# A change to a kernel

A Trainium2 kernel in raw Bass. Each change is traced through the code before it is run; then its result is given, and at the end why.

## The inputs

From the reference program:

~~~python
kernel_name = 'mk_cond_seq_d2_seqx_r2_4d7d4a'
~~~

The reference program's inputs, by name, type and shape:

~~~text
x: float32 [8, 1024, 512]
cond_2048: float32 [8, 1024]
itok_S_0_1023: int32 [1024]
mask_BxSx1_fk1: float32 [8, 1024, 1]
L0_cond_ln_w: float32 [512]
L0_cond_ln_b: float32 [512]
L0_cond_Wq: float32 [512, 512]
L0_cond_bq: float32 [512]
L0_cond_Wk: float32 [512, 512]
L0_cond_bk: float32 [512]
L0_cond_Wv: float32 [512, 512]
L0_cond_bv: float32 [512]
L0_cond_W_emb: float32 [1024, 1024]
L0_cond_b_emb: float32 [1024]
L0_cond_ln2_w: float32 [512]
L0_cond_ln2_b: float32 [512]
L0_cond_W_out: float32 [512, 512]
L0_cond_b_out: float32 [512]
L1_cond_W_ada: float32 [1024, 1536]
L1_cond_b_ada: float32 [1536]
L1_cond_gamma: float32 [512]
L1_cond_beta: float32 [512]
L1_cond_W_in: float32 [512, 2048]
L1_cond_conv_w: float32 [1024, 1, 4]
L1_cond_conv_b: float32 [1024]
L1_cond_W_xp: float32 [1024, 96]
L1_cond_W_dt: float32 [64, 1024]
L1_cond_b_dt: float32 [1024]
L1_cond_A_log: float32 [1024, 16]
L1_cond_D_param: float32 [1024]
L1_cond_W_out: float32 [1024, 512]
~~~

## The kernel

This version passes the check below. Parts that the changes do not touch are left out, as marked.

~~~python
import itertools
from contextlib import ExitStack
import concourse.bass as bass
from concourse import mybir
F32 = mybir.dt.float32
I32 = mybir.dt.int32
ALU = mybir.AluOpType
ACT = mybir.ActivationFunctionType
AX = mybir.AxisListType
P = 128
BATCH, SEQ, DIM = 8, 1024, 512
HEADS = 8
HEAD = DIM // HEADS
EMB = 1024
INNER, STATE, RANK, TAPS = 1024, 16, 64, 4
# ... lines 16 to 18 left out
KI = INNER // P
KE = EMB // P
NT = SEQ // P
CHUNK = 512
CT = CHUNK // P
CHUNKS = SEQ // CHUNK
XD = RANK + 2 * STATE
DMA = 16
VECTORS = [("L0_cond_ln_w", KD), ("L0_cond_ln_b", KD), ("L0_cond_bk", KD), ("L0_cond_ln2_w", KD), ("L0_cond_ln2_b", KD),
           ("L0_cond_b_emb", 2 * KD), ("L1_cond_b_ada", 2 * KD), ("L1_cond_gamma", KD), ("L1_cond_beta", KD),
           ("L1_cond_conv_b", KI), ("L1_cond_b_dt", KI), ("L1_cond_D_param", KI)]
COLUMN = {name: sum(n for _, n in VECTORS[:i]) for i, (name, _) in enumerate(VECTORS)}
# ... lines 31 to 39 left out
MM_RING, TR_RING = 4, 4
K_BEHIND_Q = ((), (), (), (), (), (0, 1), (2, 3), (4, 5, 6, 7))
RING = 4
UNITS = 2 * STATE
BLOCKS = 4 * UNITS
# ... lines 45 to 59 stand in the diff
XD_AT = 78
# ... lines 61 to 67 stand in the diff
LAST_Y_AT = (76, 78, 80, 82, 9, 13, 17, 20)
LAST_OUT_HALF_AT = (96, 102, 108)
ROWS_SPLIT = ((0, 1), (2,), (3,))
# ... lines 71 to 88 left out
        self.it, self.rows, self.par, self.slot, self.base, self.uses, self.ring = it, rows, par, slot, base, uses, ring
def batch_places():
    places = [Place(b, b, b % 2, 2 * b, 0, {}, 3) for b in range(BATCH)]
    count = itertools.count()
# ... lines 93 to 98 left out
        prev, more = b > 0, b < BATCH - 1
# ... lines 100 to 135 left out
def in_order(*stages):
    order = [(stage, i) for stage, n in stages for i in range(n)]
    return {use: n for n, use in enumerate(order)}
CHUNK_ORDER = in_order(("h", KD), ("xm", KI), ("xd", 1), ("C", 1), ("dt", KI), ("init", KI), ("z", KI), ("y", KI), ("out", CT))
assert len(CHUNK_ORDER) % 2 == 0 and len(W_TILES) % 2 == 0
# ... lines 141 to 149 stand in the diff
def mm_use(b, stage):
    if isinstance(b, int) and b == 0:
        return MM_FIRST[stage]
# ... lines 153 to 159 left out
def cond_mamba_kernel(nc, a):
# ... lines 161 to 168 left out
    g.b_dram = scratch("b_rows", [BATCH * CHUNKS, STATE, CHUNK])
    with ExitStack() as whole:
        def sb(name, shape, dt=F32):
            return whole.enter_context(nc.sbuf_tensor(name, shape, dt))
        g.banks = [whole.enter_context(nc.psum_tensor(f"bank{i}", [P, 512], F32)) for i in range(8)]
        g.ident = sb("ident", [P, P])
        g.cols = sb("cols", [P, VROWS])
        g.mod_l1 = sb("mod_l1", [P, BATCH, 2 * KD])
        g.decay = sb("decay", [P, KI, STATE])
# ... lines 178 to 210 left out
def column(g, name, k):
    return g.cols[:, COLUMN[name] + k:COLUMN[name] + k + 1]
def moments(nc, src, raw, mv, var, stats, aggr, var_ready, n, apart):
# ... lines 214 to 220 left out
    nc.vector.tensor_scalar(var[:, :], mv[:, :, 1], EPS, None, ALU.add).then_inc(var_ready, 1)
def normed(nc, src, mv, rs, ready):
    for t in range(NT):
        nc.vector.tensor_scalar(src[:, t, :], src[:, t, :], mv[:, t, 0:1], rs[:, t:t + 1], ALU.subtract, ALU.mult).then_inc(ready, 1)
def vector_wide(g, name, n):
    return g.cols[:, COLUMN[name]:COLUMN[name] + n].unsqueeze(2).to_broadcast([P, n, BATCH])
def rows_product(nc, g, bank, w):
    for k in range(KE):
        last = nc.tensor.matmul(g.banks[bank][0:BATCH, :], g.cond_t[:, k, :], w[:, k, :], start=(k == 0), stop=(k == KE - 1))
    return last
def rows_turned(nc, g, bank, rows):
    for m in range(2 * KD):
        last = nc.tensor.transpose(g.banks[bank][:, m * BATCH:(m + 1) * BATCH], rows[:, m * P:(m + 1) * P], g.ident[0:BATCH, 0:BATCH])
# ... lines 234 to 237 left out
def modulation(nc, g, out, rows, scale, shift, w, b, done, n):
    out = out.rearrange("p b i -> p i b")
    nc.vector.scalar_tensor_tensor(out[:, 0:KD, :], rows[:, scale:scale + KD, :], 1.0, vector_wide(g, w, KD), ALU.add, ALU.mult).then_inc(done, 1)
    nc.vector.scalar_tensor_tensor(out[:, KD:2 * KD, :], rows[:, scale:scale + KD, :], 1.0, vector_wide(g, b, KD), ALU.add, ALU.mult).then_inc(done, 1)
    nc.vector.wait_ge(done, n + 2)
    nc.vector.tensor_tensor(out[:, KD:2 * KD, :], out[:, KD:2 * KD, :], rows[:, shift:shift + KD, :], ALU.add).then_inc(done, 1)
# ... lines 244 to 249 left out
def rows_moments(nc, g, it, apart):
# ... lines 251 to 258 left out
    nc.vector.tensor_scalar(g.var[:, :], g.mv[:, :, 1], EPS, None, ALU.add).then_inc(g.var_ready, 1)
def rows_shift(nc, g, it):
    need(nc.vector, g.rs_ready, it + 1)
    nc.vector.scalar_tensor_tensor(g.shift[:, :], g.mv[:, :, 0], -1.0, g.rs[:, :], ALU.mult, ALU.mult).then_inc(g.shift_ready, 1)
def rows_normed_by_act(nc, g, n, it):
    need(nc.scalar, g.shift_ready, n)
    for t in range(CT):
        nc.scalar.activation(g.rows[:, t, :], g.rows[:, t, :], ACT.Identity, scale=g.rs[:, t:t + 1], bias=g.shift[:, t:t + 1]).then_inc(g.normed, 1)
def rows_normed(nc, g, it):
    need(nc.vector, g.rs_ready, it + 1)
    for t in range(CT):
        nc.vector.tensor_scalar(g.rows[:, t, :], g.rows[:, t, :], g.mv[:, t, 0:1], g.rs[:, t:t + 1], ALU.subtract, ALU.mult).then_inc(g.normed, 1)
def prologue(nc, a, g):
    banks, ident, cols = g.banks, g.ident, g.cols
    with ExitStack() as ctx:
        def sb(name, shape, dt=F32):
            return ctx.enter_context(nc.sbuf_tensor(name, shape, dt))
# ... lines 276 to 338 left out
        def _(pool):
            nc.gpsimd.memset(ident[:, :], 0.0).then_inc(ident_zero, 1)
# ... lines 341 to 348 left out
        def _(pe):
            pe.wait_ge(ident_ready, 1)
            pe.wait_ge(rows_loaded, (len(VECTORS) + 1) * DMA)
            nc.tensor.transpose(banks[0][:, 0:VROWS], rows[:, :], ident[0:VROWS, 0:VROWS]).then_inc(turned, 1)
            nc.tensor.transpose(banks[1][:, 0:BATCH * NT], mask_in[:, :], ident[0:BATCH * NT, 0:BATCH * NT]).then_inc(turned, 1)
            pe.wait_ge(silu_ready, 1)
            for k in range(KE):
                last = nc.tensor.transpose(banks[2][:, k * BATCH:(k + 1) * BATCH], cond_silu[:, k * P:(k + 1) * P],
                                           ident[0:BATCH, 0:BATCH])
            last.then_inc(turned, 1)
            pe.wait_ge(wide_ready, 1)
            pe.wait_ge(qkv_loaded, 3 * DMA)
            for bank, n in ((3, "q"), (4, "v")):
                for k in range(KD):
                    last = nc.tensor.matmul(banks[bank][:, :], ln_b_wide[:, k, :], g.w_qkv[n][:, k, :], start=(k == 0), stop=(k == KD - 1))
            for i in range(KD):
                for k in range(KD):
                    last = nc.tensor.matmul(banks[5][:, i:i + 1], g.w_qkv["k"][:, k, i * P:(i + 1) * P], column(g, "L0_cond_ln_b", k),
                                            start=(k == 0), stop=(k == KD - 1))
            last.then_inc(bias_ready, 1)
# ... lines 369 to 375 left out
        def _(dve):
# ... lines 377 to 386 left out
            nc.vector.tensor_scalar(g.decay[:, :, :], a_exp[:, :, :], -1.0, None, ALU.mult).then_inc(folded, 1)
# ... lines 388 to 390 left out
            nc.vector.tensor_tensor(g.q_bias[:, :], banks[3][:, :], g.q_bias[:, :], ALU.add).then_inc(folded, 1)
            nc.vector.tensor_tensor(g.v_bias[:, :], banks[4][:, :], g.v_bias[:, :], ALU.add).then_inc(folded, 1)
            nc.vector.tensor_tensor(g.k_bias[:, :], banks[5][:, 0:KD], cols[:, COLUMN["L0_cond_bk"]:COLUMN["L0_cond_bk"] + KD], ALU.add).then_inc(folded, 1)
            for n in "qkv":
                for k in range(KD):
                    last = nc.vector.tensor_scalar(g.w_qkv[n][:, k, :], g.w_qkv[n][:, k, :], column(g, "L0_cond_ln_w", k), None, ALU.mult)
# ... lines 397 to 407 left out
def layer0(nc, a, g):
    banks, ident = g.banks, g.ident
# ... lines 410 to 413 left out
    with ExitStack() as ctx:
        def sb(name, shape):
            return ctx.enter_context(nc.sbuf_tensor(name, shape, F32))
# ... lines 417 to 534 left out
        def _(pe):
            def product(use, stationary, moving, blocks):
# ... lines 537 to 539 left out
                for k in range(blocks):
                    last = nc.tensor.matmul(out[:, :], stationary(k), moving(k), start=(k == 0), stop=(k == blocks - 1))
                last.then_inc(mm_ready, 1)
            def turn(n, at, sources):
                need(pe, tr_empty, n + at - (TR_RING - 1))
                out = banks[MM_RING + at % TR_RING]
                for j, source in enumerate(sources):
                    last = nc.tensor.transpose(out[:, j * P:(j + 1) * P], source, ident[:, :])
                last.then_inc(tr_ready, 1)
            def body(b, prev, cur, more):
# ... lines 550 to 555 left out
                if prev:
# ... lines 557 to 559 left out
                    for t in range(NT):
                        need(pe, mm_empty, n + t - (MM_RING - 1))
                        for i in range(KD):
                            last = nc.tensor.matmul(banks[t % MM_RING][:, i * P:(i + 1) * P], q_t[:, i, t * P:(t + 1) * P], g.att[:, i, :],
                                                    start=True, stop=True)
                        last.then_inc(mm_ready, 1)
# ... lines 566 to 601 left out
                if cur:
# ... lines 603 to 614 left out
                    for i in range(KD):
                        for t in range(NT):
                            last = nc.tensor.matmul(banks[3][:, i * P:(i + 1) * P], k_exp[:, t, i * P:(i + 1) * P], values[:, t, i * P:(i + 1) * P],
                                                    start=(t == 0), stop=(t == NT - 1))
                    last.then_inc(kv_ready, 1)
# ... lines 620 to 664 left out
        def _(pool):
            def add_out_bias(stores):
                need(pool, res_loaded, DMA * stores)
                for t in range(NT):
                    nc.gpsimd.tensor_tensor(res[:, t, :], res[:, t, :], g.out_bias[:, :], ALU.add).then_inc(res_ready, 1)
            def body(b, prev, cur, more):
# ... lines 671 to 684 left out
                if cur:
                    for t in range(NT):
                        need(pool, q_top_ready, NT * b + t + 1)
                        heads = qy[:, t, :].rearrange("p (h d) -> p h d", h=HEADS)
                        nc.gpsimd.tensor_tensor(heads, heads, q_top[:, t, :].unsqueeze(2).to_broadcast([P, HEADS, HEAD]), ALU.add).then_inc(q_shifted, 1)
# ... lines 690 to 693 left out
        def _(dve):
            def body(b, prev, cur, more):
# ... lines 696 to 704 left out
                if prev:
                    n = mm_use(b, "y")
                    need(dve, q_inv_ready, b)
                    for t in range(NT):
                        need(dve, mm_ready, n + t + 1)
                        nc.vector.tensor_tensor(qy[:, t, :].rearrange("p (h d) -> p h d", h=HEADS),
                                                banks[t % MM_RING][:, :].rearrange("p (h d) -> p h d", h=HEADS),
                                                q_inv[:, t, :].unsqueeze(2).to_broadcast([P, HEADS, HEAD]), ALU.mult).then_inc(mm_empty, 1)
                    need(dve, mm_empty, n + NT)
                    moments(nc, qy, y_raw, y_mv, y_var, y_stats, y_aggr, y_var_ready, b - 1, started)
                if cur:
                    need(dve, mask_loaded, DMA * (b + 1))
                    nc.vector.tensor_scalar(mask_add[:, :], mask_add[:, :], 1.0, MASKED, ALU.subtract, ALU.mult).then_inc(mask_ready, 1)
                    need(dve, mask_ready, b + 1)
                    n = mm_use(b, "K")
                    for i in range(KD):
                        for half in range(2):
                            need(dve, mm_ready, n + 2 * i + half + 1)
                            nc.vector.scalar_tensor_tensor(k_t[:, i, half * 512:(half + 1) * 512], banks[(2 * i + half) % MM_RING][:, :], g.k_bias[:, i:i + 1],
                                                           mask_add[:, half * 512:(half + 1) * 512], ALU.add, ALU.add).then_inc(mm_empty, 1)
# ... lines 725 to 729 left out
                if not cur:
# ... lines 731 to 737 left out
                    nc.vector.tensor_tensor(gate, banks[3][0:BATCH, :], gate_bias, ALU.add).then_inc(ada_folded, 1)
                    dve.wait_ge(ada_folded, 5)
                    rows_normed(nc, g, 0)
                if cur:
                    n = mm_use(b, "V")
                    for t in range(NT):
                        need(dve, mm_ready, n + t + 1)
                        nc.vector.tensor_tensor(values[:, t, :], banks[t % MM_RING][:, :], g.v_bias[:, :], ALU.add).then_inc(mm_empty, 1)
# ... lines 746 to 748 left out
                if cur:
                    n = mm_use(b, "Q")
                    for t in range(NT):
                        need(dve, mm_ready, n + t + 1)
                        nc.vector.tensor_tensor(qy[:, t, :], banks[t % MM_RING][:, :], g.q_bias[:, :], ALU.add).then_inc(mm_empty, 1)
# ... lines 754 to 761 left out
                if prev and rows_kept(b - 1):
                    n = mm_use(b, "W")
                    for t in range(ROWS_KEPT):
                        need(dve, mm_ready, n + t + 1)
                        need(dve, res_ready, NT * (b - 1) + t + 1)
                        nc.vector.tensor_tensor(res[:, t, :], banks[t % MM_RING][:, :], res[:, t, :], ALU.add).then_inc(mm_empty, 1)
                if cur:
                    for t in range(NT):
                        need(dve, q_exp_ready, NT * b + t + 1)
                        nc.vector.tensor_reduce(q_sum[:, t, :], qy[:, t, :].rearrange("p (h d) -> p h d", h=HEADS), AX.X, ALU.add).then_inc(q_summed, 1)
# ... lines 772 to 775 left out
                    for h in range(2):
                        at = slice(h * HEAD, (h + 1) * HEAD)
                        nc.vector.tensor_tensor(g.att[at, :, at], banks[3][at, :].rearrange("p (i d) -> p i d", i=KD)[:, :, at],
                                                k_inv[at, :].unsqueeze(2).to_broadcast([HEAD, KD, HEAD]), ALU.mult).then_inc(att_ready, 1)
            nc.vector.memset(k_sum[:, :], 0.0).then_inc(started, 1)
            iterations(dve, body)
def layer1(nc, a, g):
    banks, ident = g.banks, g.ident
# ... lines 784 to 788 left out
    with ExitStack() as ctx:
        def sb(name, shape):
            return ctx.enter_context(nc.sbuf_tensor(name, shape, F32))
        def sem(name):
            return ctx.enter_context(nc.semaphore(name))
        w_xp = sb("w_xp", [P, KI, XD])
# ... lines 795 to 801 stand in the diff
        zs = sb("zs", [P, KI, CHUNK])
        dt = sb("dt", [P, 2, 4, CHUNK])
        acc = sb("acc", [P, 2, CT, 512])
# ... lines 805 to 811 stand in the diff
        w_part = sb("w_part", [P, 2, 2, DIM])
        mod_cur = sb("mod1_cur", [P, 2 * KD])
        halo = sb("halo", [P, KI, TAPS - 1])
        carry = h_in[:, 0, 0, :].rearrange("p (j s) -> p j s", j=KI)
        state_banks, decay_banks, work_banks = banks[0:2], banks[3:6], [banks[6], banks[7], banks[2]]
        weights_loaded, w_y_loaded, d_ready = sem("weights1_loaded"), sem("w_y_loaded"), sem("d_ready")
# ... lines 818 to 830 left out
        da_ready, inputs_ready, scanned, turned, summed, carried = (sem(n) for n in ("da_ready", "inputs_ready", "scanned", "turned1", "summed", "carried"))
        state_scaled, state_pooled = sem("state_scaled"), sem("state_pooled")
        h_loaded = [sem(f"h_loaded{i}") for i in range(W_RING)]
# ... lines 834 to 858 left out
            return slots[:, (place.slot + jg) % SLOTS, :, :]
        def x_row(place, j):
            return slots[:, (place.slot + j // 4) % SLOTS, j % 4, :]
# ... lines 862 to 868 stand in the diff
            return PLACES[w // NT], w % NT
        w_first = Place(0, 0, 0, 0, 0, {("W", w): w for w in range(len(W_TILES))}, 2)
        def w_landed(eng, b, t):
# ... lines 872 to 893 left out
        def _(sp):
            def load_h(w, before):
# ... lines 896 to 898 left out
                sp.dma_start(h_in[:, w % W_RING, :, :], g.h_dram[b, t].rearrange("p (k c) -> p k c", c=P)).then_inc(h_loaded[w % W_RING], DMA)
            def load_next_h(w):
                if w < len(W_TILES):
                    place, i = w_place(w - W_RING)
# ... lines 903 to 920 left out
            def store_b(place):
                apart(sp, *read_by(place, "xd", 0))
                sp.dma_start(g.b_dram[bass.ds(place.it, 1)].rearrange("o s t -> (o s) t"), xd[RANK:RANK + STATE, :]).then_inc(b_stored, DMA)
# ... lines 924 to 1002 left out
            def turn(b):
                place, prev, more = PLACES[b], b > 0, b < BATCH - 1
                for s in range(UNITS):
# ... lines 1006 to 1026 left out
                    if s == 18 and not more:
                        sp.wait_ge(inputs_ready, UNITS * b + STATE)
# ... lines 1029 to 1034 left out
            def first_chunk():
# ... lines 1036 to 1040 left out
                for w in range(W_RING):
# ... lines 1042 to 1058 left out
            def both_chunks():
                for w in range(len(W_TILES)):
                    load_h(w, filled_by(w_first, "W", w - W_RING) if w >= W_RING else None)
# ... lines 1062 to 1066 left out
                def body(b):
                    for c in range(CHUNKS):
# ... lines 1069 to 1073 left out
                        for s in range(STATE):
# ... lines 1075 to 1083 left out
                load_w_y()
                batches(sp, body)
            last_rows = slots[:, 1:SLOTS, :, :].rearrange("p s r n -> p (s r) n")
# ... lines 1087 to 1093 stand in the diff
                for t in range(CT):
                    last = nc.tensor.transpose(out[:, t * P:(t + 1) * P], g.rows[:, t, i * P:(i + 1) * P], ident[:, :])
                last.then_inc(fills(place, "h", i), 1)
            def project_in(place, stage, m, ks, loads):
# ... lines 1098 to 1103 left out
                for k in ks:
                    last = nc.tensor.matmul(work_bank(place, stage, m)[:, :], w_in[:, m % W_IN_RING, k, :], h_t[:, place.par, k, :],
                                            start=(k == 0), stop=(k == KD - 1))
                if ks[-1] == KD - 1:
                    last.then_inc(fills(place, stage, m), 1)
            def project_w(place, i, w, ks):
                if ks[0] == 0:
                    claimed(pe, place, "W", i)
                    need(pe, h_loaded[w % W_RING], DMA * (w // W_RING + 1))
                for k in ks:
                    last = nc.tensor.matmul(work_bank(place, "W", i)[:, :], h_in[:, w % W_RING, k, :], g.w_out[:, k, :], start=(k == 0), stop=(k == KD - 1))
                if ks[-1] == KD - 1:
                    last.then_inc(fills(place, "W", i), 1)
            def project_xd(place, js):
# ... lines 1118 to 1120 left out
                for j in js:
                    need(pe, xm_ready, KI // 2 * place.it + j // 2 + 1)
                    last = nc.tensor.matmul(work_bank(place, "xd", 0)[0:XD, :], w_xp[:, j, :], x_row(place, j), start=(j == 0), stop=(j == KI - 1))
                if js[-1] == KI - 1:
                    last.then_inc(fills(place, "xd", 0), 1)
            def c_turned(place):
                out = claimed(pe, place, "C", 0)
                need(pe, *read_by(place, "xd", 0))
                for t in range(CT):
                    last = nc.tensor.transpose(out[:, t * XD:(t + 1) * XD], xd[:, t * P:(t + 1) * P], ident[0:XD, 0:XD])
                last.then_inc(fills(place, "C", 0), 1)
            def project_dt(place, j):
                out = claimed(pe, place, "dt", j)
                if j == 0:
                    need(pe, *read_by(place, "xd", 0))
# ... lines 1136 to 1143 stand in the diff
                    last = nc.tensor.transpose(bank[:, j * P:(j + 1) * P], hs[:, slot, j, t * P:(t + 1) * P], ident[:, :])
                last.then_inc(turned, 1)
            def states_turned_on(it, q, t):
# ... lines 1147 to 1149 left out
                need(pe, summed, CT * UNITS * it + max(n - 1, 0))
                states_to(state_banks[t % 2], q % RING, t)
            def states_turned(U, t):
# ... lines 1153 to 1158 left out
                states_to(state_banks[t % 2], U % RING, t)
            def sums_turned(out, j):
                for t in range(CT):
                    last = nc.tensor.transpose(out[:, t * P:(t + 1) * P], acc[:, j // 4, t, j % 4 * P:(j % 4 + 1) * P], ident[:, :])
                return last
            def y_turned(place, j):
                U = UNITS * place.it + STATE * (j // 4 + 1)
                need(pe, summed, sums_before(U))
# ... lines 1167 to 1169 left out
            def y_turned_on(place, j):
                need(pe, summed, CT * UNITS * (place.it + 1))
                out = claimed(pe, place, "y", j)
                sums_turned(out, j).then_inc(fills(place, "y", j), 1)
            def project_out(place, t, js):
# ... lines 1175 to 1178 left out
                for j in js:
                    if t == 0 and j % 4 == 0 and ("y", j + 3) in place.uses:
                        apart(pe, *read_by(place, "y", j + 3))
                    last = nc.tensor.matmul(work_bank(place, "out", t)[:, :], zs[:, j, t * P:(t + 1) * P], w_y[:, j, :], start=(j == 0), stop=(j == KI - 1))
                if js[-1] == KI - 1:
                    last.then_inc(fills(place, "out", t), 1)
            def turn(b):
                place, prev, more = PLACES[b], b > 0, b < BATCH - 1
                before, after = PLACES[b - 1] if prev else None, PLACES[b + 1] if more else None
                for n in range(BLOCKS):
                    states_turned(UNITS * b + n // 4, n % 4)
# ... lines 1190 to 1253 left out
            def both_chunks():
                for w in range(len(W_TILES)):
                    project_w(w_first, w, w, range(KD))
                def body(b):
                    for c in range(CHUNKS):
# ... lines 1259 to 1271 left out
                        for q in range(UNITS):
# ... lines 1273 to 1284 left out
        def _(act):
# ... lines 1286 to 1288 left out
            def norm_modulated(place, i, mod):
                src = filled(place, "h", i)
                nc.scalar.activation(h_t[:, place.par, i, :], src[:, :], ACT.Identity, scale=mod[:, i:i + 1],
# ... lines 1292 to 1297 left out
            def first_tap(place, m):
                src = filled(place, "xm", m)
                nc.scalar.activation(x_row(place, m), src[:, :], ACT.Identity, scale=g.taps[:, m, TAPS - 1:TAPS],
                                     bias=column(g, "L1_cond_conv_b", m)).then_inc(first_tapped, 1)
# ... lines 1302 to 1318 left out
            def keep_c(place):
                src = filled(place, "C", 0)
                nc.scalar.copy(c_t[:, place.par, :, :], src[:, 0:CT * XD].rearrange("p (t x) -> p t x", x=XD)[:, :, RANK + STATE:]).then_inc(empties(place, "C", 0), 1)
            def split_dt(place, j, positive):
# ... lines 1323 to 1328 stand in the diff
                part = dt[:, half, :, :]
                nc.scalar.activation(part, part, ACT.Exp, scale=-1.0).then_inc(dt_exp, 1)
            def log_dt(place, half):
# ... lines 1332 to 1337 stand in the diff
            def decays(N):
                U, j = N // 4, N % 4
                H, s = U // STATE, U % STATE
                if N % (4 * STATE) == 0:
                    need(act, dt_ready, H + 1)
                need(act, scanned, N - 2)
                nc.scalar.activation(decay_banks[N % 3][:, :], dt[:, H % 2, j, :], ACT.Exp,
                                     scale=g.decay[:, 4 * (H % 2) + j, s:s + 1]).then_inc(da_ready, 1)
            def decays_on(it, k):
                s, j = k // KI, k % KI
                if k < KI:
                    need(act, dt_ready, 2 * it + j // 4 + 1)
                need(act, scanned, BLOCKS * it + (k - 2 if k >= 3 else 0))
                nc.scalar.activation(decay_banks[k % 3][:, :], dt[:, j // 4, j % 4, :], ACT.Exp, scale=g.decay[:, j, s:s + 1]).then_inc(da_ready, 1)
# ... lines 1352 to 1358 stand in the diff
                after = PLACES[b + 1] if more else None
                for n in range(BLOCKS):
                    N, U = BLOCKS * b + n, UNITS * b + n // 4 - 1
                    if more:
                        for m, at in enumerate((37, 40, 49, 58, 67, 70, 73, 76)):
                            if n == at:
                                if m == 0:
                                    need(act, dt_ready, 2 * b + 2)
                                if m == 4:
                                    need(act, inputs_ready, UNITS * b + STATE)
# ... lines 1369 to 1381 stand in the diff
                                need(act, inputs_ready, UNITS * b)
                            split_dt(place, 4 + j, slots[:, (place.slot + 2) % SLOTS, :, :])
                    if n == 12:
# ... lines 1385 to 1387 left out
                    if more:
                        if n == 15:
                            rows_normed_by_act(nc, g, b + 1, b + 1)
                        for i, at in enumerate((20, 24, 27, 28)):
                            if n == at:
                                norm_modulated(after, i, g.mod_l1[:, b + 1, :])
# ... lines 1394 to 1399 stand in the diff
                            keep_c(after)
                        for j, at in enumerate((91, 92, 96, 97)):
                            if n == at:
# ... lines 1403 to 1407 left out
                    for m, at in enumerate((80, 82, 90, 100, 103, 106, 122, 125) if more else (55, 58, 61, 64, 67, 70, 73, 76)):
                        if n == at:
                            keep_z(place, m)
                    for i in range(NT):
                        if n == W_AT[i] + 6 and b < W_TURNS:
                            keep_w(place, i, NT * b + i)
                        if n == W_AT[i] + 6 - BLOCKS and 0 < b <= W_TURNS:
# ... lines 1415 to 1424 stand in the diff
                    first_tap(place, 2 * pair)
                    first_tap(place, 2 * pair + 1)
# ... lines 1427 to 1430 left out
                    split_dt(place, j, g.rows)
                exp_dt(place, 0)
# ... lines 1433 to 1438 stand in the diff
                    turn(b)
            def both_chunks():
                for w in range(len(W_TILES)):
                    keep_w(w_first, w, w)
                def body(b):
                    for c in range(CHUNKS):
# ... lines 1445 to 1455 left out
                        for half in range(2):
                            if half:
                                need(act, dt_ready, 2 * it + 1)
                            for j in range(4 * half, 4 * half + 4):
# ... lines 1460 to 1467 stand in the diff
                            keep_z(place, m)
                        silu_z(place, 0)
# ... lines 1470 to 1473 left out
        def _(pool):
# ... lines 1475 to 1480 left out
            def add_w(q, first, second):
# ... lines 1482 to 1484 left out
                nc.gpsimd.dma_start(x1_tiles[b][t:t + 2].rearrange("t p d -> p t d"), w_part[:, q % 2, :, :], accum_op=ALU.add).then_inc(w_added[q % 2], DMA)
# ... lines 1486 to 1490 left out
            def add_dt(H):
# ... lines 1492 to 1494 left out
                nc.gpsimd.tensor_tensor(part, part, positive, ALU.add).then_inc(dt_ready, 1)
            def dt_x(H):
# ... lines 1497 to 1502 left out
                nc.gpsimd.tensor_tensor(part, dt[:, jg, :, :], part, ALU.mult).then_inc(u_ready, 1)
            def inputs(U):
                H = U // STATE
                if U % STATE == 0:
# ... lines 1507 to 1509 left out
                nc.gpsimd.tensor_tensor(hs[:, U % RING, :, :], slots[:, H % SLOTS, :, :], b_wide[:, U % B_RING, :].unsqueeze(1).to_broadcast([P, 4, CHUNK]),
                                        ALU.mult).then_inc(inputs_ready, 1)
            def inputs_on(place, q):
# ... lines 1513 to 1515 left out
                if half == 0:
                    need(pool, b_loaded[s % B_RING], DMA * (STATE // B_RING * place.it + s // B_RING + 1))
                need(pool, turned, CT * UNITS * place.it + CT * (q - RING + 1))
                nc.gpsimd.tensor_tensor(hs[:, q % RING, :, :], x_group(place, half), b_wide[:, s % B_RING, :].unsqueeze(1).to_broadcast([P, 4, CHUNK]),
                                        ALU.mult).then_inc(inputs_ready, 1)
# ... lines 1521 to 1523 left out
            def add_y(b, k, y):
                apart(pool, fin_loaded[k % 2], DMA * (NT // 2 * b + k // 2 + 1))
                nc.gpsimd.indirect_dma_start(fin[:, k % 2, :], None, y, bass.IndirectOffsetOnAxis(g.idx_first[:, k:k + 1], axis=0),
                                             compute_op=ALU.add).then_inc(fin_added[k % 2], DMA)
            def add_y_rows6(k):
                i = k % CT
                need(pool, rows6_loaded[i], DMA * (k // CT + 1))
                nc.gpsimd.indirect_dma_start(g.rows[:, i, :], None, chunk_of_y(BATCH - 2), bass.IndirectOffsetOnAxis(g.idx_first[:, k:k + 1], axis=0),
                                             compute_op=ALU.add).then_inc(rows6_added[i], DMA)
# ... lines 1533 to 1541 stand in the diff
                    U = UNITS * b + s
                    if more:
                        if s == 3:
# ... lines 1545 to 1559 left out
                    for i, at in enumerate(ADD_W_AT):
                        q = NT // 2 * (b - at // UNITS) + i
                        if s == at % UNITS and 0 <= q < len(W_TILES) // 2:
# ... lines 1563 to 1583 left out
            def first_chunk():
# ... lines 1585 to 1588 left out
                for k in range(NT):
                    nc.gpsimd.indirect_dma_start(slots[:, 1 + k // 4, k % 4, :], None, chunk_of_y(BATCH - 1), bass.IndirectOffsetOnAxis(g.idx_first[:, k:k + 1], axis=0),
                                                 compute_op=ALU.add).then_inc(last_added[k // (NT // 2)], DMA)
# ... lines 1592 to 1607 left out
        def _(dve):
# ... lines 1609 to 1611 left out
            def tap(place, m, back):
# ... lines 1613 to 1617 left out
                last = back == TAPS - 1
                nc.vector.scalar_tensor_tensor(row[:, back:], bank[:, 0:CHUNK - back], w, row[:, back:], ALU.mult,
                                               ALU.add).then_inc(empties(place, "xm", m) if last else tap_done, 1)
            def halo_taps(place, m, done):
                row = x_row(place, m)
                need(dve, first_tapped, KI * place.it + m + 1)
                for back in range(1, TAPS):
                    need(dve, halo_done, done + back - 1)
                    nc.vector.scalar_tensor_tensor(row[:, 0:back], halo[:, m, TAPS - 1 - back:], g.taps[:, m, TAPS - 1 - back:TAPS - back],
                                                   row[:, 0:back], ALU.mult, ALU.add).then_inc(halo_done, 1)
                need(dve, halo_done, done + TAPS - 1)
            def finish_dt(place, half):
                it, part = place.it, dt[:, half, :, :]
                need(dve, dt_log, 2 * it + half + 1)
                nc.vector.tensor_tensor(part, part, g.rows[:, :, :], ALU.add).then_inc(dt_ready, 1)
# ... lines 1633 to 1637 left out
                nc.vector.tensor_tensor(x, part, x, ALU.mult).then_inc(u_ready, 1)
            def scan(N):
# ... lines 1640 to 1643 left out
                nc.vector.tensor_tensor_scan(block, decay_banks[N % 3][:, :], block, 0.0, ALU.mult, ALU.add).then_inc(scanned, 1)
            def scan_on(it, b, c, q):
                for k in range(4 * q, 4 * q + 4):
                    s, j = k // KI, k % KI
                    need(dve, da_ready, BLOCKS * it + k + 1)
                    need(dve, inputs_ready, UNITS * it + q + 1)
                    need(dve, carried, BLOCKS * (b + c))
                    out = hs[:, q % RING, k % 4, :]
                    nc.vector.tensor_tensor_scan(out, decay_banks[k % 3][:, :], out, carry[:, j, s:s + 1] if c else 0.0,
                                                 ALU.mult, ALU.add).then_inc(scanned, 1)
# ... lines 1654 to 1656 left out
            def add_state(part, t, scale):
                nc.vector.scalar_tensor_tensor(part, state_banks[t % 2][:, :], scale, part, ALU.mult, ALU.add).then_inc(summed, 1)
            def add_states_on(place, q, t):
# ... lines 1660 to 1663 left out
                else:
                    need(dve, summed, CT * UNITS * it + CT * (q - 2) + t + 1)
                need(dve, turned, CT * UNITS * it + CT * q + t + 1)
                add_state(acc[:, jg, t, :], t, c_t[:, place.par, t, s:s + 1])
            def add_states(U, t):
                b, jg, s = U // UNITS, U // STATE % 2, U % STATE
                if s == 0:
# ... lines 1671 to 1677 stand in the diff
            def added_at(U, step):
                lag = LAG if U < DIRECT else 0
                return (step - lag,) if U >= 0 and 0 <= step - lag < tiles_of(U) else ()
            def gate_y(place, j):
                need(dve, zs_ready, 2 * place.it + j // 4 + 1)
                need(dve, *filled_by(place, "y", j))
                nc.vector.tensor_tensor(zs[:, j, :], work_bank(place, "y", j)[:, :], zs[:, j, :], ALU.mult).then_inc(empties(place, "y", j), 1)
            def gate_out(place, t):
                need(dve, *filled_by(place, "out", t))
                nc.vector.tensor_tensor(fin[:, t % 2, :], work_bank(place, "out", t)[:, :], gate[:, :], ALU.mult).then_inc(empties(place, "out", t), 1)
# ... lines 1688 to 1699 left out
            def next_rows():
                nc.vector.tensor_scalar(g.idx_in[:, :], g.idx_in[:, :], SEQ, None, ALU.add).then_inc(idx_in_ready, 1)
            def turn(b):
                place, prev, more = PLACES[b], b > 0, b < BATCH - 1
                before, after = PLACES[b - 1] if prev else None, PLACES[b + 1] if more else None
                for n in range(BLOCKS):
                    N, U = BLOCKS * b + n, UNITS * b + n // 4 - 1
# ... lines 1707 to 1709 left out
                    for j, at in enumerate((111, 113, 117, 119, 15, 19, 23, 26) if more else (82, 84, 86, 88, 15, 19, 23, 26)):
# ... lines 1711 to 1716 left out
                    if more:
# ... lines 1718 to 1721 left out
                        for m, at in enumerate((38, 41, 50, 59, 68, 71, 74, 77)):
# ... lines 1723 to 1727 left out
            def first_chunk():
# ... lines 1729 to 1734 left out
                for t in range(CT):
                    add_states(UNITS * BATCH - 1, t)
                b = BATCH - 1
                need(dve, zs_ready, 2 * BATCH)
                for j in range(4):
                    dve.wait_ge(end_turned, j + 1)
                    nc.vector.tensor_tensor(zs[:, 4 + j, :], end_banks[j][:, :], zs[:, 4 + j, :], ALU.mult).then_inc(end_gated, 1)
                for t in range(CT):
                    gate_out_of(b, t)
            def both_chunks():
                def body(b):
                    for c in range(CHUNKS):
# ... lines 1747 to 1763 left out
                        for q in range(UNITS):
# ... lines 1765 to 1768 left out
                            gate_y(place, j)
                        for t in range(CT):
                            gate_out_on(place, t, b)
# ... lines 1772 to 1780 stand in the diff
    f"L1_cond_{n}" for n in ("W_ada", "b_ada", "gamma", "beta", "W_in", "conv_w", "conv_b", "W_xp", "W_dt", "b_dt", "A_log", "D_param", "W_out")]
def kernel(**inputs):
    import numpy as np
# ... lines 1784 to 1794 left out
~~~

## The check

Each version is built for the chip and then run in the instruction-level simulator with its race detector on. The run must end, and the outputs must be finite and agree with the reference within bounds. A version can fail by a data race, a semaphore race, a deadlock, NaN or inf, wrong values, a read of memory that it has not written, or a refusal by the build. The simulator fills memory that was never written with NaN and refuses most reads of bytes that still belong to an earlier tile.

## Change 1, to the kernel above

~~~diff
--- before.py
+++ after.py
@@ -45,15 +45,17 @@
 W_IN_RING = 4
 B_RING = 4
 SCALED_RING = 2
-DVE_TILES = 3
+THREE_TILES = 16
 LAG = 1
 SLOTS = 3
-W_RING = 3
+DIAG_RING = 2
+W_RING = 2
 W_TURNS = BATCH - 1
 DIRECT = BATCH * UNITS - 4
 DT_AT = (86, 87, 91, 92, 0, 1, 5, 6)
 Y_AT = (105, 107, 111, 113, 9, 13, 17, 20)
 INIT_AT = (106, 108, 112, 114, 10, 14, 18, 21)
+DIAG_AT = (100, 103, 112, 114, 120, 122, 17, 20)
 H_AT = (15, 19, 22, 23)
 OUT_AT = (24, 36, 45, 54)
 XM_AT = (30, 33, 42, 51, 60, 63, 66, 69)
@@ -61,7 +63,7 @@
 C_AT = 88
 Z_AT = (72, 75, 84, 93, 96, 99, 115, 118)
 ADD_W_AT = (7, 30, 32, 37)
-H_IN_AT = (-1, 2, 5, 7, 24, 27, 30, 31)
+H_IN_AT = (3, 5, 7, 8, 27, 30, 31, 32)
 W_AT = (7, 11, 89, 101, 106, 110, 121, 130)
 LAST_OUT_AT = (24, 30, 36, 42)
 LAST_Z_AT = (48, 51, 54, 57, 60, 63, 66, 69)
@@ -141,9 +143,14 @@
 class Shared:
     pass
 def tiles_of(U):
-    return DVE_TILES if U < DIRECT else CT
+    if U >= DIRECT:
+        return CT
+    return 3 if U % STATE < THREE_TILES else 2
+TILES_BEFORE = [0, *itertools.accumulate(tiles_of(U) for U in range(BATCH * UNITS))]
 def sums_before(U):
-    return DVE_TILES * U + (CT - DVE_TILES) * max(U - DIRECT, 0)
+    return TILES_BEFORE[U]
+def scaled_before(U):
+    return CT * U - TILES_BEFORE[U]
 def need(eng, semaphore, value):
     if not (isinstance(value, int) and value <= 0):
         eng.wait_ge(semaphore, value)
@@ -795,7 +802,7 @@
         w_dt = sb("w_dt", [RANK, INNER])
         w_y = sb("w_y", [P, KI, DIM])
         w_in = sb("w_in", [P, W_IN_RING, KD, P])
-        d_diag = sb("d_diag", [P, KI, P])
+        d_diag = sb("d_diag", [P, DIAG_RING, P])
         h_t = sb("h1_t", [P, 2, KD, CHUNK])
         xd = sb("xd", [XD, CHUNK])
         slots = sb("slots", [P, SLOTS, 4, CHUNK])
@@ -805,7 +812,7 @@
         hs = sb("hs", [P, RING, 4, CHUNK])
         b_wide = sb("b_wide", [P, B_RING, CHUNK])
         c_t = sb("c_t", [P, 2, CT, STATE])
-        scaled = sb("scaled", [P, SCALED_RING, CT - DVE_TILES, 512])
+        scaled = sb("scaled", [P, SCALED_RING, 2, 512])
         gate = sb("gate_wide", [P, DIM])
         fin = sb("fin", [P, 2, DIM])
         h_in = sb("h_in", [P, W_RING, KD, P])
@@ -862,7 +869,7 @@
         def state_read(U, t):
             if t < tiles_of(U):
                 return summed, sums_before(U) + t + 1
-            return state_scaled, (CT - DVE_TILES) * U + t - DVE_TILES + 1
+            return state_scaled, scaled_before(U) + t - tiles_of(U) + 1
         def pooled(U):
             return state_pooled, DMA * min(U, DIRECT)
         def w_place(w):
@@ -1087,7 +1094,6 @@
             either(sp, first_chunk, both_chunks)
         @block.tensor
         def _(pe):
-            pe.wait_ge(d_ready, KI)
             def norm_turned(place, i):
                 need(pe, g.normed, CT * place.rows + CT)
                 out = claimed(pe, place, "h", i)
@@ -1136,8 +1142,9 @@
                 nc.tensor.matmul(out[:, :], w_dt[:, j * P:(j + 1) * P], xd[0:RANK, :], start=True, stop=True).then_inc(fills(place, "dt", j), 1)
             def x_turned(place, j):
                 out = claimed(pe, place, "init", j)
+                need(pe, d_ready, KI * place.it + j + 1)
                 for t in range(CT):
-                    last = nc.tensor.matmul(out[:, t * P:(t + 1) * P], x_row(place, j)[:, t * P:(t + 1) * P], d_diag[:, j, :], start=True, stop=True)
+                    last = nc.tensor.matmul(out[:, t * P:(t + 1) * P], x_row(place, j)[:, t * P:(t + 1) * P], d_diag[:, j % DIAG_RING, :], start=True, stop=True)
                 last.then_inc(fills(place, "init", j), 1)
             def states_to(bank, slot, t):
                 for j in range(4):
@@ -1323,6 +1330,8 @@
                 src = filled(place, "dt", j)
                 nc.scalar.activation(positive[:, j % 4, :], src[:, :], ACT.Relu, bias=column(g, "L1_cond_b_dt", j))
                 nc.scalar.activation(dt[:, j // 4, j % 4, :], src[:, :], ACT.Abs, bias=column(g, "L1_cond_b_dt", j)).then_inc(empties(place, "dt", j), 1)
+            def exp_and_log_tables():
+                nc.scalar.preload_act_table_set("natural_log_exp_and_others")
             def exp_dt(place, half):
                 for j in range(4 * half, 4 * half + 4)[-place.ring:]:
                     need(act, *read_by(place, "dt", j))
@@ -1332,6 +1341,8 @@
                 need(act, dt_exp, 2 * place.it + half + 1)
                 part = dt[:, half, :, :]
                 nc.scalar.activation(part, part, ACT.Ln, bias=1.0).then_inc(dt_log, 1)
+            def diagonal(j):
+                nc.scalar.activation(d_diag[:, j % DIAG_RING, :], ident[:, :], ACT.Copy, scale=column(g, "L1_cond_D_param", j)).then_inc(d_ready, 1)
             def start_sum(place, j):
                 src = filled(place, "init", j)
                 nc.scalar.copy(acc[:, j // 4, :, j % 4 * P:(j % 4 + 1) * P], src[:, :].rearrange("p (t d) -> p t d", t=CT)).then_inc(empties(place, "init", j), 1)
@@ -1352,7 +1363,7 @@
             def scale_state(U, t):
                 need(act, turned, CT * U + t + 1)
                 need(act, *pooled(U - SCALED_RING + 1))
-                nc.scalar.activation(scaled[:, U % SCALED_RING, t - DVE_TILES, :], state_banks[t % 2][:, :], ACT.Copy,
+                nc.scalar.activation(scaled[:, U % SCALED_RING, t - tiles_of(U), :], state_banks[t % 2][:, :], ACT.Copy,
                                      scale=c_t[:, U // UNITS % 2, t, U % STATE:U % STATE + 1]).then_inc(state_scaled, 1)
             def turn(b):
                 place, prev, more = PLACES[b], b > 0, b < BATCH - 1
@@ -1369,13 +1380,18 @@
                                 first_tap(after, m)
                     if N + 3 < BLOCKS * BATCH:
                         decays(N + 3)
-                    if 0 <= U < DIRECT and n % 4 >= DVE_TILES:
+                    if 0 <= U < DIRECT and n % 4 >= tiles_of(U):
                         scale_state(U, n % 4)
                     for j, at in enumerate((111, 113, 117, 119, 16, 19, 23, 26)):
                         if n == at and (j >= 4 or more):
                             start_sum(place if j >= 4 else after, j)
+                    for j, at in enumerate(DIAG_AT):
+                        if n == at:
+                            if more or j >= 6:
+                                diagonal(j)
                     if n == 2 and prev:
                         silu_z(PLACES[b - 1], 1)
+                        exp_and_log_tables()
                     for j, at in enumerate((5, 6, 10, 11)):
                         if n == at:
                             if j == 0:
@@ -1394,6 +1410,7 @@
                         for pair, at in enumerate((43, 61, 74, 79)):
                             if n == at:
                                 silu_x(after, pair)
+                                exp_and_log_tables()
                         if n == 88:
                             keep_xd(after)
                         if n == 94:
@@ -1415,10 +1432,14 @@
                             keep_w(PLACES[b - 1], i, NT * (b - 1) + i)
                     if n == (105 if more else 66):
                         silu_z(place, 0)
+                        exp_and_log_tables()
                     if n == 78 and not more:
                         silu_z(place, 1)
+                        exp_and_log_tables()
             def first_chunk():
                 place = PLACES[0]
+                for j in range(DIAG_RING):
+                    diagonal(j)
                 for i in range(KD):
                     norm_modulated(place, i, g.mod_l1[:, 0, :])
                 for pair in range(KI // 2):
@@ -1433,6 +1454,7 @@
                 log_dt(place, 0)
                 for j in range(4):
                     start_sum(place, j)
+                    diagonal(j + DIAG_RING)
                 for N in range(3):
                     decays(N)
                 for b in range(BATCH):
@@ -1460,8 +1482,12 @@
                                 split_dt(place, j, g.rows)
                             exp_dt(place, half)
                             log_dt(place, half)
+                        for j in range(DIAG_RING):
+                            diagonal(j)
                         for j in range(KI):
                             start_sum(place, j)
+                            if j + DIAG_RING < KI:
+                                diagonal(j + DIAG_RING)
                         for k in range(BLOCKS):
                             decays_on(it, k)
                         for m in range(KI):
@@ -1533,9 +1559,12 @@
             def chunk_of_y(b):
                 return g.y_dram[b % 2][0:CHUNK, :]
             def pool_state(U):
-                need(pool, state_scaled, (CT - DVE_TILES) * (U + 1))
+                need(pool, state_scaled, scaled_before(U + 1))
                 need(pool, *pooled(U))
-                nc.gpsimd.dma_start(acc[:, U // STATE % 2, DVE_TILES:, :], scaled[:, U % SCALED_RING, :, :], accum_op=ALU.add).then_inc(state_pooled, DMA)
+                n = tiles_of(U)
+                if U % STATE == THREE_TILES and U % STATE > 0:
+                    need(pool, summed, sums_before(U))
+                nc.gpsimd.dma_start(acc[:, U // STATE % 2, n:, :], scaled[:, U % SCALED_RING, 0:CT - n, :], accum_op=ALU.add).then_inc(state_pooled, DMA)
             def turn(b):
                 prev, more = b > 0, b < BATCH - 1
                 for s in range(UNITS):
@@ -1671,7 +1700,7 @@
                     need(dve, *read_by(PLACES[b], "init", 4 * jg + 3))
                 else:
                     need(dve, summed, sums_before(U - 1) + min(t, tiles_of(U - 1) - 1) + 1)
-                if t >= DVE_TILES:
+                if t >= 2:
                     need(dve, *pooled(DIRECT))
                 need(dve, turned, CT * U + t + 1)
                 add_state(acc[:, jg, t, :], t, c_t[:, b % 2, t, s:s + 1])
@@ -1772,9 +1801,6 @@
                     next_rows()
                 batches(dve, body)
             end_banks = [banks[3], banks[4], banks[5], banks[0]]
-            for j in range(KI):
-                nc.vector.tensor_scalar(d_diag[:, j, :], ident[:, :], column(g, "L1_cond_D_param", j), None, ALU.mult).then_inc(d_ready, 1)
-            dve.wait_ge(d_ready, KI)
             either(dve, first_chunk, both_chunks)
 INPUTS = ["x", "cond_2048", "itok_S_0_1023", "mask_BxSx1_fk1"] + [
     f"L0_cond_{n}" for n in ("ln_w", "ln_b", "Wq", "bq", "Wk", "bk", "Wv", "bv", "W_emb", "b_emb", "ln2_w", "ln2_b", "W_out", "b_out")] + [
~~~

### Trace

1. The diff, hunk by hunk.
 - Constants: DVE_TILES goes; THREE_TILES = 16, DIAG_RING = 2 and DIAG_AT arrive; W_RING goes 3 to 2; H_IN_AT moves.
 - sums_before becomes table driven, and scaled_before is new.
 - d_diag shrinks from [P, 8, P] to [P, 2, P]; scaled grows from one tile to two per slot.
 - state_read uses scaled_before.
 - PE: the opening wait on d_ready goes; x_turned waits on d_ready per use.
 - ACT: exp_and_log_tables, diagonal, a new scaled index, and new calls in turn, first_chunk and both_chunks.
 - Pool: pool_state takes its size from tiles_of and has a conditional wait on summed.
 - DVE: add_states has `if t >= 2` in place of `if t >= DVE_TILES`; the d_diag build at the end goes.

2. Tile counts. STATE = 16, so U % STATE runs 0..15, and `3 if U % STATE < THREE_TILES else 2` always gives 3. DIRECT = 8*32 - 4 = 252. For U < 252 tiles_of(U) = 3; for U = 252..255 it is 4. TILES_BEFORE[1] = 3 and TILES_BEFORE[252] = 756; TILES_BEFORE[253] = 760. The old formula gives 3*253 + 1*1 = 760. The accumulated list has 257 entries, so index 256 exists. scaled_before(1) = 4 - 3 = 1 and scaled_before(252) = 1008 - 756 = 252, the old counts. These agree.

3. scaled and pool_state. With n = 3 the DMA adds scaled[:, slot, 0:1, :] into acc[:, half, 3:, :]. ACT writes index t - tiles_of(U) = 3 - 3 = 0. Both sides are one tile of 512 columns. U % STATE == 16 never holds, so the new summed wait is never issued. The second tile of each slot is never written and never read. Space: d_diag loses 3 KiB per partition, h_in loses 2 KiB, and scaled gains 4 KiB, so the sum falls by 1 KiB.

4. d_diag as a ring of two: can ACT overwrite a diagonal that PE still reads? diagonal(j) carries no wait. In turn, diagonals 2 and 3 are at n = 112 and 114, behind start_sum 0 and 1 at 111 and 113. Each start_sum begins with `filled(place, "init", j)`, thus after the x_turned matmuls for j. Diagonals 4 and 5 at 120 and 122 follow start_sum 2 and 3 at 117 and 119. Diagonals 6 and 7 at 17 and 20 follow start_sum 4 and 5 at 16 and 19. The next 0 and 1, at 100 and 103, follow start_sum 6 and 7 at 23 and 26. Those waits stand earlier on the same ACT queue, which the Trainium skill ("PSUM — Partial Sum Buffer") states is strict FIFO. The reuse is closed.

5. The d_ready counts. first_chunk issues 2, then 4 in its start_sum loop, for 6; turn 0 issues j = 6, 7 to reach 8, then six for batch 1 to reach 14. x_turned for batch 1, j = 5 asks 8*1 + 6 = 14. The last turn issues only 6 and 7, giving 64 = 8*7 + 8. In both_chunks each trip issues 2 + 6 = 8, matching KI * place.it. PE's init 2 at 112 depends on ACT's 112, which depends on start_sum 0, filled at PE's 106; no cycle arises there. ident and g.cols were already the operands of the removed DVE build, and a Copy with a [P, 1] scale is already used in scale_state.

6. W_RING = 2. carry views h_in[:, 0, 0, :] as 8 x 16 = 128 columns, still valid. The refill waits of load_next_h are left out in part; w_place(w - W_RING) follows the constant. Nothing printed breaks here.

7. The table preload. It names a set with both exp and ln, and writes no buffer. A following silu needs another set; the Trainium skill ("ScalarE: Activation LUTs") says the back end puts a load before each activation that needs one. The builder call's own definition is not printed, so no fault is drawn from it.

8. add_states. The printed body is:
 `if t >= 2:` then `need(dve, *pooled(DIRECT))`, standing at function level after the if/else on s.
 pooled(252) returns state_pooled and DMA * min(252, 252) = 16*252 = 4032. Formerly the guard was t >= 3, and t = 3 is reached only where tiles_of(U) = 4, that is U >= 252. There the wait sensibly asks for all pooled additions to be finished. Does t = 2 now occur for an early U? added_at(0, step) has lag = LAG = 1 and returns step - 1 while 0 <= step - 1 < tiles_of(0) = 3. Steps 1, 2 and 3 give t = 0, 1, 2. So U = 0, t = 2 takes the new branch, at n = 7 of turn 0, where U = 7//4 - 1 = 0 and step is 3.

9. Can state_pooled reach 4032 while DVE stands at that wait? The printed increment is in pool_state, 16 for each U. pool_state(U) needs state_scaled >= scaled_before(U + 1) = U + 1. scale_state(U, 3) on ACT needs turned >= 4U + 4, which needs hs filled by the scans of U. The scans are on DVE: scan(N) increments scanned, and DVE is halted within turn 0 after only a handful of scans. ACT's decays(N) needs scanned >= N - 2, so ACT also stops soon. PE cannot transpose states that were not scanned. At most the first one or two states are pooled, leaving state_pooled near 16 or 32, against 4032. A middle trip (U = 100, t = 2) would also ask 4032.

10. Does another path avoid it? both_chunks uses add_states_on, without this wait. The choice in either(...) is a runtime test whose lines are left out. first_chunk is the path with turn(b), for which this schedule is laid out. If it is taken, the stop is certain on every schedule; a cross-engine wait cycle DVE -> Pool -> ACT -> PE -> DVE exists.

11. Weighing. The diagonal ring, counts and sizes close. The widened guard makes DVE wait in turn 0 for the completion of all 252 pooled additions, which depend on later scans of DVE itself. No wrong write is found before that point. The forecast is a hang in layer 1, with the only escape being inputs that select both_chunks.

Verdict before the run: it deadlocks (chance of passing: 4 in 100).

### Result

The version deadlocked.

~~~text
DeadlockException: Deadlock detected!
simulate(): machine quiescent with 51 timeline(s) still parked — deadlock:
  core 0 I-20354: parked on SemWait { wait: SyncWait { sync_type: semaphore, id: 235, ant_name: Some("scanned"), wait_mode: sem_ge_imm, wait_value: Some(9), wait_reg: None }, receive_overhead_ns: 8 }
  core 0 I-26696: parked on SemWait { wait: SyncWait { sync_type: semaphore, id: 103, ant_name: Some("var1_ready"), wait_mode: sem_ge_imm, wait_value: Some(2), wait_reg: None }, receive_overhead_ns: 35 }
  core 0 I-29675: parked on SemWait { wait: SyncWait { sync_type: semaphore, id: 240, ant_name: Some("state_pooled"), wait_mode: sem_ge_imm, wait_value: Some(4032), wait_reg: None }, receive_overhead_ns: 11 }
[cut]
~~~

## Trying a fix

Steps 8 and 9 found this: the wait for `state_pooled` at 4032 is `need(dve, *pooled(DIRECT))`, reached at U = 0, t = 2; `scanned` at 9 fits `decays(11)`. The guard need cover only U >= `DIRECT`, and only tiles pooled before it. The list is cut.

~~~diff
--- before.py
+++ after.py
@@ -1701,5 +1701,5 @@
                 else:
                     need(dve, summed, sums_before(U - 1) + min(t, tiles_of(U - 1) - 1) + 1)
-                if t >= 2:
+                if U >= DIRECT and t >= tiles_of(DIRECT - 1):
                     need(dve, *pooled(DIRECT))
                 need(dve, turned, CT * U + t + 1)
~~~

`tiles_of(251)` is 3, so the wait returns to exactly U = 252 to 255 with t = 3, as before the change, and no earlier sum asks for 4032. The diagonal ring and its counts close in steps 4 and 5. The risk left is `W_RING = 2` with the moved `H_IN_AT`, whose refill lines are partly left out: a second stall or race could appear there. No space is added, so a pass is the likelier result. Chance of passing: 85 in 100.

The patched version passed the check.

The run confirms that narrowing the guard ends the deadlock; no chip ran the patched version. It cures the fault: 4032 is awaited only from U = `DIRECT` on, for the tile that the DMAs add to. The patch gives up no part of the change and no overlap. Restoring the literal bound 3 would serve equally while `THREE_TILES` is 16, but would not follow a smaller value. The smaller rings passed with it, not in a run of their own.

## Why change 1 failed

The deciding rule comes from the code: a wait must not depend on later work of its own queue. Before the change, `t >= DVE_TILES` meant t >= 3, which DVE reaches only where `tiles_of(U)` is 4, at U >= 252, when the scans behind the pooled additions are already issued. A chip would hang too, since the Trainium skill ("PSUM — Partial Sum Buffer") makes VectorE's queue strict FIFO.

The trace in hindsight. Step 8 found the guard and its first trip, and step 9 closed the cycle. False in step 9: "leaving state_pooled near 16 or 32". ACT parks at n = 8, before `scale_state(1, 3)` at n = 11, so at most one state is pooled and the value is at most 16. Steps 2 to 5 recount correctly. Step 6 rested partly on left-out refill lines and step 7 on an unprinted builder call; the patched version keeps both changes and passes in the simulator, which says nothing of the chip. Step 10 left the choice of path open; the wait for 4032 shows the path with `turn(b)` was taken.

To carry over. When a tile index guard such as `t >= DVE_TILES` becomes a smaller constant, evaluate it for the earliest state that now passes it, and check that the awaited total does not depend on later work of the waiting engine.
